# A change to a kernel

A Trainium2 kernel in Tile for eight cores. Each change is traced through the code before it is run; then its result is given, and at the end why.

## The inputs

From the reference program:

~~~python
kernel_name = 'mk_macaron_d1_jaxref_r8_3f96a9'
~~~

The reference program's inputs, by name, type and shape, before any split over the cores:

~~~text
L0_attn_x: bfloat16 [2, 1024, 128]
L0_attn_W_in: bfloat16 [128, 128]
L0_attn_W_k: bfloat16 [256, 128]
L0_attn_W_v: bfloat16 [256, 128]
L0_attn_W_q: bfloat16 [256, 128]
L0_attn_W_beta: bfloat16 [256, 128]
L0_attn_b_beta: bfloat16 [8, 32]
L0_attn_W_out: bfloat16 [128, 256]
L0_ffn_centroids: bfloat16 [64, 128]
L0_ffn_expert_biases: bfloat16 [64]
L0_ffn_Ws_up: bfloat16 [128, 64]
L0_ffn_Ws_down: bfloat16 [64, 128]
L0_ffn_W_up: bfloat16 [64, 128, 64]
L0_ffn_W_down: bfloat16 [64, 64, 128]
~~~

## The kernel

This version passes the check below.

~~~python
import contextlib
from concourse import mybir
import concourse.bass as bass
from concourse.masks import make_identity
F32 = mybir.dt.float32
BF = mybir.dt.bfloat16
AF = mybir.ActivationFunctionType
OP = mybir.AluOpType
AX = mybir.AxisListType
D = 128
E = 64
NP = E // 2
TOK = 256
HALO = 64
GS = 16
W = HALO - GS
DECAY = 0.85
L = 32
C = TOK // L
T = TOK + HALO
NS = W + L
SEAM = 1.5 * 2.0 ** -7
def input_shard_spec():
    return {}
class Ctx:
    pass
def load_consts(g):
    nc, cp = g.nc, g.cp
    ins = g.ins
    g.eps = cp.tile([128, 1], F32, name="eps")
    nc.vector.memset(g.eps[:], 1e-5)
    g.junk = cp.tile([128, 1], F32, name="junk")
    g.identf = cp.tile([128, 128], F32, name="identf")
    make_identity(nc, g.identf[:])
    g.ident = cp.tile([128, 128], BF, name="ident")
    nc.vector.tensor_copy(g.ident[:], g.identf[:])
    preload(g, AF.Sqrt, g.eps)
def preload(g, func, after):
    g.nc.scalar.activation(g.junk[:1], after[:1, :1], func, scale=0.0)
def load_weights(g):
    nc, cp, ins = g.nc, g.cp, g.ins
    g.wup = cp.tile([128, E, 64], BF, name="wup")
    g.wdn = cp.tile([128, 2, NP // 2, D], BF, name="wdn")
    g.cent = cp.tile([64, D], BF, name="cent")
    g.brep = cp.tile([128, E], BF, name="brep")
    g.wsup = cp.tile([128, 128], BF, name="wsup")
    g.wsdn = cp.tile([128, D], BF, name="wsdn")
    def up(eng, lo, hi):
        eng.dma_start(out=g.wup[:, lo:hi, :], in_=ins["L0_ffn_W_up"][lo:hi, :, :].rearrange("e d f -> d e f"))
    def down(eng, a, lo, hi):
        src = ins["L0_ffn_W_down"][32 * a:32 * a + 32, :, :].rearrange("e (i r) d -> (e i) r d", i=4)
        eng.dma_start(out=g.wdn[:, a, lo:hi, :], in_=src[:, lo:hi, :])
    nc.gpsimd.memset(g.wsup[:, 64:], 0.0)
    nc.gpsimd.memset(g.wsdn[64:], 0.0)
    nc.scalar.dma_start(out=g.cent[:], in_=ins["L0_ffn_centroids"][:, :])
    nc.scalar.dma_start(out=g.brep[:], in_=ins["L0_ffn_expert_biases"][:].unsqueeze(0).to_broadcast([128, E]))
    nc.scalar.dma_start(out=g.wsup[:, :64], in_=ins["L0_ffn_Ws_up"][:, :])
    up(nc.scalar, 0, 8)
    nc.gpsimd.dma_start(out=g.wsdn[:64], in_=ins["L0_ffn_Ws_down"][:, :])
    up(nc.sync, 8, 20)
    up(nc.sync, 20, 32)
    for r in (0, 8):
        down(nc.sync, 0, r, r + 8)
    up(nc.sync, 32, 48)
    up(nc.sync, 48, 64)
    for r in (0, 8):
        down(nc.sync, 1, r, r + 8)
def load_attention_weights(g):
    nc, cp, ins = g.nc, g.cp, g.ins
    g.wnat = {}
    for n, ch in (("W_in", 1), ("W_k", 2), ("W_q", 2), ("W_v", 2), ("W_beta", 2)):
        t = cp.tile([128, ch, D], BF, name="nat_" + n)
        nc.sync.dma_start(out=t[:], in_=ins["L0_attn_" + n][:, :].rearrange("(c p) d -> p c d", p=128))
        g.wnat[n] = t
    g.wonat = cp.tile([128, 256], BF, name="nat_wo")
    nc.sync.dma_start(out=g.wonat[:], in_=ins["L0_attn_W_out"][:, :])
    g.bb = cp.tile([1, 256], BF, name="bb")
    nc.sync.dma_start(out=g.bb[:], in_=ins["L0_attn_b_beta"][:, :].rearrange("h n -> (h n)").unsqueeze(0))
def build_consts(g):
    nc, cp = g.nc, g.cp
    t = g.irep0 = cp.tile([128, 32], F32, name="irep0")
    nc.vector.tensor_reduce(t[:], g.identf[:].rearrange("p (u i) -> p i u", u=4), axis=AX.X, op=OP.add)
    g.irep = cp.tile([128, 4, 32], BF, name="irep")
    nc.vector.tensor_copy(g.irep[:], t[:].unsqueeze(1).to_broadcast([128, 4, 32]))
def build_masks(g):
    nc, cp = g.nc, g.cp
    t2 = cp.tile([128, 4], F32, name="cmask0")
    nc.vector.tensor_reduce(t2[:], g.identf[:].rearrange("p (a c x) -> p c a x", a=4, c=4), axis=AX.XY, op=OP.add)
    g.cmask = cp.tile([128, 4, 32], BF, name="cmask")
    nc.vector.tensor_copy(g.cmask[:], t2[:].unsqueeze(2).to_broadcast([128, 4, 32]))
def build_key_masks(g):
    nc, cp = g.nc, g.cp
    g.ksc = cp.tile([128, 1], F32, name="ksc")
    nc.vector.tensor_reduce(g.ksc[:], g.identf[:].rearrange("p (b x) -> p b x", x=8)[:, :, 0:4], axis=AX.XY, op=OP.add,
                            negate=True)
    g.kmask = cp.tile([128, 4, 32], BF, name="kmask")
    nc.vector.tensor_scalar(g.kmask[:], g.cmask[:], g.ksc[:], None, op0=OP.mult)
def build_rest(g):
    nc, cp = g.nc, g.cp
    g.bones = cp.tile([128, 128], BF, name="bones")
    nc.gpsimd.memset(g.bones[:], 0.0)
    for u in range(4):
        nc.gpsimd.memset(g.bones[32 * u:32 * u + 32, 32 * u:32 * u + 32], 1.0)
    g.bonesf = cp.tile([128, 128], F32, name="bonesf")
    nc.gpsimd.tensor_copy(g.bonesf[:], g.bones[:])
    g.onesf = cp.tile([128, 128], F32, name="onesf")
    nc.gpsimd.memset(g.onesf[:], 1.0)
    g.ones = cp.tile([1, 128], BF, name="ones")
    nc.gpsimd.memset(g.ones[:], 1.0)
    hmt = cp.tile([128, 8], F32, name="hmt")
    nc.gpsimd.memset(hmt[:], 1.0)
    nc.gpsimd.memset(hmt[:, 0:8:4], 0.0)
    g.hm = cp.tile([128, 1], F32, name="hm")
    pv = nc.gpsimd.partition_id()
    nc.gpsimd.tensor_copy(g.hm[:], hmt[:, bass.ds(pv, 1)])
    rk = cp.tile([128, 32], F32, name="rk")
    for i in range(32):
        nc.gpsimd.memset(rk[:, i:i + 1], -DECAY ** (GS - 1 - i) if i < GS else 0.0)
    nc.gpsimd.tensor_tensor(rk[:], rk[:], g.irep0[:], op=OP.mult)
    g.rk = rk
def build_weights(g):
    g.gw = g.cp.tile([128, 1], F32, name="gw")
    g.nc.vector.tensor_reduce(g.gw[:], g.rk[:], axis=AX.X, op=OP.add)
def alloc_scan(g):
    nc, cp = g.nc, g.cp
    NB, G = T // L, C // 2
    def zeroed(shape, name, eng):
        t = cp.tile(shape, BF, name=name)
        dims = "abcde"[:len(shape) - 1]
        eng.memset(t[:].rearrange("p %s -> p (%s)" % (" ".join(dims), " ".join(dims))).bitcast(F32), 0.0)
        return t
    g.KQ = zeroed([128, L, NB, 2, 8], "KQ", nc.gpsimd)
    g.VT = zeroed([128, L, NB, 2, 8], "VT", nc.gpsimd)
    g.DR = [[zeroed([128, 128], "DR%d_%d" % (q, k), nc.gpsimd) for k in range(3)] for q in range(G)]
    g.DH = [zeroed([128, L + 1, 128], "DH%d" % q, nc.gpsimd) for q in range(G)]
    g.xstart = [cp.tile([128, 128], BF, name="xst%d" % q) for q in range(G)]
    g.xend = [cp.tile([128, 128], BF, name="xen%d" % q) for q in range(G)]
def transpose_weight(g, bank, n):
    src = g.wnat[n]
    ch = src.shape[1]
    t = g.wT[n] = g.cp.tile([128, ch * 128], BF, name="T_" + n)
    p = bank(BF)
    for c in range(ch):
        g.nc.tensor.transpose(p[:, c * 128:c * 128 + 128], src[:, c, :], g.ident[:])
    yield 1
    g.nc.vector.tensor_copy(t[:], p[:, :ch * 128])
def transpose_w_out(g, bank):
    nc, cp = g.nc, g.cp
    wrep = cp.tile([128, 4, 2, 2, 32], BF, name="wrep")
    g.worep = cp.tile([128, 4, D], BF, name="worep")
    for c in range(2):
        yield 1
        nc.vector.tensor_copy(wrep[:, :, c], g.wonat[:].rearrange("p (h u i) -> p u h i", h=2, u=4))
        yield 1
    for h in range(0, 4, 2):
        p = bank(BF)
        for k in range(2):
            nc.tensor.transpose(p[:, k * 128:k * 128 + 128], wrep[:, h + k].rearrange("p c h i -> p (c h i)"), g.ident[:])
        yield 1
        nc.vector.tensor_copy(g.worep[:, h:h + 2, :].rearrange("p h d -> p (h d)"), p[:, :256])
        yield 1
def later(fn, *args):
    yield 1
    fn(*args)
def ln_stats(g, sb, xt, sizes):
    nc = g.nc
    k = len(sizes)
    mv = sb.tile([128, k, 2], F32, name="ln_mv", tag="ln_mv", bufs=1)
    rs = sb.tile([128, k], F32, name="ln_rs", tag="ln_rs", bufs=1)
    if min(sizes) < 128:
        nc.vector.memset(mv[:], 1.0)
    sts = [sb.tile([128, 6], F32, name="ln_st") for _ in sizes]
    for i, n in enumerate(sizes):
        nc.vector.bn_stats(sts[i][:n], xt[i][:n])
    for i, n in enumerate(sizes):
        nc.vector.bn_aggr(mv[:n, i, :], sts[i][:n])
    nc.scalar.activation(rs[:], mv[:, :, 1], AF.Sqrt, bias=g.eps[:])
    preload(g, AF.Silu, rs)
    ri = sb.tile([128, k], F32, name="ln_ri", tag="ln_ri", bufs=1)
    nc.vector.reciprocal(ri[:], rs[:])
    return mv, ri
def layernorm(g, sb, xt, sizes, outs):
    mv, ri = ln_stats(g, sb, xt, sizes)
    for i, n in enumerate(sizes):
        g.nc.vector.tensor_scalar(outs[i][:n], xt[i][:n], mv[:n, i, 0:1], ri[:n, i:i + 1], op0=OP.subtract, op1=OP.mult)
def ffn(g, src, dst, sizes, tagp, then=None, mid={}, ph_bufs=2, ahead=4, warm=0, ordered=False):
    nc, tc = g.nc, g.tc
    offs = [sum(sizes[:i]) for i in range(len(sizes))]
    tiles = list(enumerate(sizes))
    TT = sum(sizes)
    wide = len(sizes) > 2
    with tc.sbuf_pool(name=tagp + "sb", bufs=1) as sb1, tc.sbuf_pool(name=tagp + "wk", bufs=3) as sb, \
            tc.psum_pool(name=tagp + "py", bufs=1) as py, tc.psum_pool(name=tagp + "pw", bufs=1) as pw, \
            tc.psum_pool(name=tagp + "ph", bufs=ph_bufs) as p1, \
            contextlib.nullcontext() if ordered else tc.manual_schedule(engines={
                mybir.EngineType.PE, mybir.EngineType.DVE, mybir.EngineType.Activation}):
        def bank(dt=F32):
            return pw.tile([128, 512 if dt == F32 else 1024], dt, name="wb", tag="wb", bufs=3)
        if wide:
            yT = py.tile([128, TT], F32, name="yT")
        else:
            ys = [py.tile([128, D], F32, name="y%d" % i) for i in range(len(sizes))]
        def junk(n):
            for _ in range(n):
                nc.tensor.matmul((yT if wide else ys[0])[:, :128], lhsT=g.ident[:], rhs=g.ident[:], start=True, stop=True)
        xdt, idt = (BF, g.ident) if wide else (F32, g.identf)
        xT = sb1.tile([128, TT], F32, name="xT")
        xnT = sb1.tile([128, TT], BF, name="xnT")
        cwT = sb1.tile([128, 2, TT], BF, name="cwT")
        s2 = sb1.tile([128, len(sizes)], F32, name="s2")
        nc.vector.memset(s2[:], 1.0)
        pt = bank(xdt)
        for i, n in tiles:
            nc.tensor.transpose(pt[:, offs[i]:offs[i] + n], src[i][:n], idt[:n, :n])
        nc.scalar.copy(xT[:], pt[:, :TT])
        junk(warm)
        pa = bank()
        for i, n in tiles:
            nc.tensor.matmul(pa[:n, E * i:E * i + E], lhsT=xT[:, offs[i]:offs[i] + n], rhs=g.centT[:], start=True, stop=True)
        mv, ri = ln_stats(g, sb, src, sizes)
        xns = [sb1.tile([128, D], BF, name="xn%d" % i) for i in range(len(sizes))]
        for i, n in tiles:
            nc.vector.tensor_scalar(xns[i][:n], src[i][:n], mv[:n, i, 0:1], ri[:n, i:i + 1], op0=OP.subtract, op1=OP.mult)
        hri = sb1.tile([128, len(sizes)], F32, name="hri")
        nc.vector.tensor_scalar(hri[:], ri[:], 0.5, None, op0=OP.mult)
        pt = bank(BF)
        for i, n in tiles:
            nc.tensor.transpose(pt[:, offs[i]:offs[i] + n], xns[i][:n], g.ident[:n, :n])
        nc.scalar.copy(xnT[:], pt[:, :TT])
        bis, ths = [], []
        for i, n in tiles:
            bi = sb.tile([128, E], F32, name="bi")
            nc.vector.scalar_tensor_tensor(bi[:n], pa[:n, E * i:E * i + E], ri[:n, i:i + 1], g.brep[:n], op0=OP.mult, op1=OP.add)
            bis.append(bi)
        for i, n in tiles:
            th = sb.tile([128, E], F32, name="th")
            nc.scalar.activation(th[:n], pa[:n, E * i:E * i + E], AF.Tanh, scale=hri[:n, i:i + 1])
            ths.append(th)
        m8s, rps, mks, w2s = ([sb.tile([128, k], F32, name=nm) for _ in sizes]
                              for nm, k in (("m8", 8), ("rp", E), ("mk", E), ("w2", E)))
        for i, n in tiles:
            nc.vector.max(m8s[i][:n], bis[i][:n])
        for i, n in tiles:
            nc.vector.match_replace(out=rps[i][:n], in_to_replace=m8s[i][:n], in_values=bis[i][:n], imm_value=-3.0e38)
        for i, n in tiles:
            nc.vector.tensor_tensor(mks[i][:n], rps[i][:n], bis[i][:n], op=OP.not_equal)
        for i, n in tiles:
            nc.vector.scalar_tensor_tensor(w2s[i][:n], ths[i][:n], 1.0, mks[i][:n], op0=OP.add, op1=OP.mult, accum_out=s2[:n, i:i + 1])
        r2 = sb.tile([128, len(sizes)], F32, name="r2", bufs=1)
        nc.vector.tensor_scalar(r2[:], s2[:], 2e-8, None, op0=OP.add)
        nc.vector.reciprocal(r2[:], r2[:])
        def expert_weights(a, wait=False):
            cws = []
            if wait:
                yield 1
            for i, n in tiles:
                cw = sb.tile([128, 32, 4], BF, name="cw")
                nc.vector.tensor_scalar(cw[:n], w2s[i][:n, 32 * a:32 * a + 32].unsqueeze(2).to_broadcast([n, 32, 4]),
                                        r2[:n, i:i + 1], None, op0=OP.mult)
                cws.append(cw)
            yield 1
            pc = bank(BF)
            for i, n in tiles:
                nc.tensor.transpose(pc[:, offs[i]:offs[i] + n], cws[i][:n].rearrange("p e i -> p (e i)"), g.ident[:n, :n])
            yield 1
            nc.vector.tensor_copy(cwT[:, a, :], pc[:, :TT])
        def down(w, hw, start, stop):
            if wide:
                nc.tensor.matmul(yT[:], lhsT=w, rhs=hw, start=start, stop=stop)
            else:
                for i, n in tiles:
                    nc.tensor.matmul(ys[i][:n], lhsT=hw[:, offs[i]:offs[i] + n], rhs=w, start=start, stop=stop)
        groups = list(range(-2, NP, 2))
        hs = {}
        def first(p):
            ph = p1.tile([128, 2, 512 if wide else TT], F32, name="ph", tag="ph")
            k = 1 if p < 0 else 2
            for c in range(k):
                a, r = divmod(p + c, NP // 2)
                w = g.wsup[:] if p < 0 else g.wup[:, 32 * a:32 * a + 32, :].rearrange("d e (i r) -> d (e i) r", i=4)[:, :, r]
                nc.tensor.matmul(ph[:, c, :TT], lhsT=w, rhs=xnT[:], start=True, stop=True)
            h = hs[p] = sb1.tile([128, k, TT], BF, name="h%d" % p)
            nc.scalar.activation(h[:], ph[:, :k, :TT], AF.Silu)
        def second(p):
            if p < 0:
                down(g.wsdn[:], hs[p][:, 0], True, False)
                return
            a, r = divmod(p, NP // 2)
            hw = sb.tile([128, 2, TT], BF, name="hw")
            nc.vector.tensor_tensor(hw[:], hs[p][:], cwT[:, a, :].unsqueeze(1).to_broadcast([128, 2, TT]), op=OP.mult)
            for c in range(2):
                down(g.wdn[:, a, r + c, :], hw[:, c], False, p + c == NP - 1)
        side = []
        for k in range(len(groups) + ahead):
            if k in mid:
                side.append(mid[k](bank))
            if k == ahead + 2:
                side.append(expert_weights(1, True))
            if k < len(groups):
                first(groups[k])
            if k == ahead - 1:
                for _ in expert_weights(0):
                    pass
            side = [x for x in side if next(x, None) is not None]
            if k >= ahead:
                second(groups[k - ahead])
            side = [x for x in side if next(x, None) is not None]
        if then:
            preload(g, then, hs[groups[-1]][:, 0])
        if wide:
            ysb = sb1.tile([128, TT], F32, name="ysb")
            nc.vector.tensor_copy(ysb[:], yT[:])
            ys = [bank()[:, :D] for _ in sizes]
            for i, n in tiles:
                nc.tensor.transpose(ys[i][:n], ysb[:, offs[i]:offs[i] + n], g.identf[:])
        for i, n in tiles:
            nc.vector.scalar_tensor_tensor(dst[i][:n], ys[i][:n], 0.5, src[i][:n], op0=OP.mult, op1=OP.add)
def warm_up(g, bank, n):
    for _ in range(n):
        g.nc.tensor.matmul(bank[:], lhsT=g.ident[:], rhs=g.wup[:, 0:8, :].rearrange("p e f -> p (e f)"), start=True, stop=True)
def attention(g, xt, sizes):
    nc, tc = g.nc, g.tc
    offs = [sum(sizes[:i]) for i in range(len(sizes))]
    NB = T // L
    G = C // 2
    with tc.sbuf_pool(name="at", bufs=1) as a1, tc.sbuf_pool(name="atw", bufs=2) as aw:
        KQ, VT, DH, DR = g.KQ, g.VT, g.DH, g.DR
        brep = a1.tile([128, L, NB, 64], BF, name="betarep")
        KN2 = a1.tile([128, NS, 128], BF, name="KN2")
        xnT = a1.tile([128, T], BF, name="axnT")
        xpT = a1.tile([128, 1 + T + L - 1], BF, name="axpT")
        xps = a1.tile([128, L, NB], BF, name="axps")
        nc.gpsimd.memset(xpT[:], 0.0)
        xp = xpT[:, 1:1 + T]
        bd = nc.dram_tensor("beta_d", [4, T, 64], BF)
        AHEAD = 8
        def window(t, s):
            b, r = divmod(s, L)
            return t[:, r, b:b + C, :, :].rearrange("p c h x -> p (c h x)")
        with tc.psum_pool(name="ap0", bufs=8) as p0:
            def bank(dt=F32):
                return p0.tile([128, 512 if dt == F32 else 1024], dt, name="bk", tag="bk")
            xns = [aw.tile([128, D], BF, name="axn%d" % i, bufs=1) for i in range(len(sizes))]
            mv, ri = ln_stats(g, aw, xt, sizes)
            for i, n in enumerate(sizes):
                (nc.gpsimd if i == 2 else nc.vector).tensor_scalar(xns[i][:n], xt[i][:n], mv[:n, i, 0:1], ri[:n, i:i + 1],
                                                                   op0=OP.subtract, op1=OP.mult)
            px = bank()
            for i, n in enumerate(sizes):
                o = offs[i]
                pt = bank(BF)
                nc.tensor.transpose(pt[:, :n], xns[i][:n], g.ident[:n, :n])
                (nc.scalar.copy if i == 2 else nc.vector.tensor_copy)(xnT[:, o:o + n] if i == 0 else xnT[:, HALO + i - 1:T:2], pt[:, :n])
            nc.tensor.matmul(px[:, :T], lhsT=g.wT["W_in"][:], rhs=xnT[:], start=True, stop=True)
            nc.scalar.activation(xp[:, :HALO], px[:, :HALO], AF.Silu, scale=g.hm[:])
            nc.scalar.activation(xp[:, HALO:], px[:, HALO:T], AF.Silu)
            nc.vector.tensor_copy(xps[:].rearrange("p s b -> p b s"), xpT[:, 1 + GS:1 + GS + T].rearrange("p (b s) -> p b s", s=L))
            cs = [slice(hh * 128, hh * 128 + 128) for hh in range(2)]
            ss = aw.tile([128, 3, 8], F32, name="ss", bufs=1)
            nc.gpsimd.memset(ss[:], 1.0)
            order = tc.manual_schedule(engines={mybir.EngineType.PE, mybir.EngineType.DVE, mybir.EngineType.Activation,
                                                mybir.EngineType.Pool})
            order.__enter__()
            pk = [bank() for _ in sizes]
            kt = [aw.tile([128, 256], BF, name="kt%d" % i, bufs=1) for i in range(len(sizes))]
            for i, n in enumerate(sizes):
                nc.tensor.matmul(pk[i][:n, :256], lhsT=xp[:, offs[i]:offs[i] + n], rhs=g.wT["W_k"][:], start=True, stop=True)
                sq = aw.tile([128, 256], F32, name="sq", bufs=3)
                nc.scalar.activation(sq[:n], pk[i][:n, :256], AF.Square)
                nc.vector.tensor_reduce(ss[:n, i, :], sq[:n].rearrange("p (h j) -> p h j", h=8), axis=AX.X, op=OP.add)
            def blocks(dst, src, eng, us=range(4)):
                for u in us:
                    r = slice(32 * u, 32 * u + 32)
                    eng(dst(u)[r].rearrange("p s b -> p b s"), src[r].rearrange("p (b s) -> p b s", s=L))
            act, dve, pool = nc.scalar.copy, nc.vector.tensor_copy, nc.gpsimd.tensor_copy
            xf = xps[:].rearrange("p s b -> p (s b)")
            pbs = []
            for o in range(0, T, 128):
                n = min(128, T - o)
                pb = bank()
                nc.tensor.matmul(pb[:n, :256], lhsT=g.ones[:, :n], rhs=g.bb[:], start=True, stop=False)
                nc.tensor.matmul(pb[:n, :256], lhsT=xf[:, o:o + n], rhs=g.wT["W_beta"][:], start=False, stop=True)
                pbs.append((o, n, pb))
            def beta(o, n, pb):
                tb = aw.tile([128, 256], F32, name="tb", bufs=3)
                nc.scalar.activation(tb[:n], pb[:n, :256], AF.Tanh, scale=0.5)
                bt = aw.tile([128, 4, 2, 32], BF, name="bt", bufs=3)
                nc.vector.tensor_scalar(bt[:n].rearrange("p u h i -> p h u i"), tb[:n].rearrange("p (h u i) -> p h u i", h=2, u=4),
                                        0.5, 0.5, op0=OP.mult, op1=OP.add)
                nc.sync.dma_start(out=bd[:, o:o + n, :].rearrange("u t x -> t u x"), in_=bt[:n].rearrange("p u h i -> p u (h i)"))
                bl = brep[:].rearrange("p s b x -> p (s b) x")
                for lo, hi in ((0, 10), (10, 40), (40, 128)) if o == 0 else ((o, o + n),):
                    src = bd[:, lo:hi, :].rearrange("u t x -> u (t x)").unsqueeze(1).to_broadcast([4, 32, (hi - lo) * 64])
                    nc.sync.dma_start(out=bl[:, lo:hi, :].rearrange("p t x -> p (t x)"), in_=src)
            beta(*pbs[0])
            rn = aw.tile([128, 3, 8], F32, name="rn", bufs=1)
            preload(g, AF.Sqrt, sq)
            nc.scalar.activation(rn[:], ss[:], AF.Sqrt)
            preload(g, AF.Silu, rn[:, 0])
            pvs = []
            for hh in range(2):
                pv = bank()
                nc.tensor.matmul(pv[:, :T], lhsT=g.wT["W_v"][:, cs[hh]], rhs=xpT[:, 1 + GS:1 + GS + T], start=True, stop=True)
                pvs.append(pv[:, :T])
            def v_blocks(hh, eng, us):
                blocks(lambda u: VT[:, :, :, hh, u], pvs[hh], eng, us)
            vs = aw.tile([128, T], BF, name="vs", bufs=1)
            nc.vector.tensor_copy(vs[:], pvs[0])
            blocks(lambda u: VT[:, :, :, 0, u], vs[:], pool)
            v_blocks(1, dve, (0,))
            ra = aw.tile([128, 3, 8], F32, name="ra", bufs=1)
            nc.vector.tensor_scalar(ra[:], rn[:], -1.0, -1e-6, op0=OP.mult, op1=OP.add)
            nc.vector.reciprocal(ra[:], ra[:])
            for i, n in enumerate(sizes):
                nc.vector.tensor_tensor(kt[i][:n].rearrange("p (h j) -> p h j", h=8), pk[i][:n, :256].rearrange("p (h j) -> p h j", h=8),
                                        ra[:n, i, :].unsqueeze(2).to_broadcast([n, 8, 32]), op=OP.mult)
            for k in (1, 2):
                beta(*pbs[k])
            v_blocks(1, act, (2, 3))
            pkT = [bank(BF) for _ in range(2)]
            for hh in range(2):
                nc.tensor.transpose(pkT[hh][:, T:T + GS], DR[0][0][:GS, :], g.ident[:GS, :GS])
            for i, n in enumerate(sizes):
                for hh in range(2):
                    nc.tensor.transpose(pkT[hh][:, offs[i]:offs[i] + n], kt[i][:n, cs[hh]], g.ident[:n, :n])
            pgv = []
            for i, n in enumerate(sizes):
                pv = bank()
                nc.tensor.matmul(pv[:n, :256], lhsT=xp[:, offs[i]:offs[i] + n], rhs=g.wT["W_v"][:], start=True, stop=True)
                pgv.append(pv)
            gv = []
            for i, n in enumerate(sizes):
                t = aw.tile([128, 256], BF, name="gv%d" % i, bufs=1)
                nc.scalar.activation(t[:n], pgv[i][:n, :256], AF.Copy, scale=g.gw[:n])
                gv.append(t)
            for hh in range(2):
                blocks(lambda u: KQ[:, :, :, hh, u], pkT[hh][:, GS:GS + T], dve)
            pkf = bank()
            for hh in range(2):
                pq = bank()
                nc.tensor.matmul(pq[:, :T], lhsT=g.wT["W_q"][:, cs[hh]], rhs=xpT[:, GS:GS + T], start=True, stop=True)
                blocks(lambda u: KQ[:, :, :, hh, 4 + u], pq[:, :T], act)
            v_blocks(1, dve, (1,))
            X0 = a1.tile([128, G, 2, 2, 32], BF, name="X0")
            X = [X0[:, q].rearrange("p c h i -> p (c h i)") for q in range(G)]
            warm_up(g, pkf, 3)
            for row, cs_ in enumerate(((0, 2, 6), (1, 3, 7), (4,), (5,))):
                pg = bank()
                for k, c in enumerate(cs_):
                    tok = L * c
                    i = 0 if tok < HALO else 1 + (tok - HALO) // 128
                    r = slice(tok - offs[i], tok - offs[i] + 32)
                    for h in range(8):
                        hh, u = divmod(h, 4)
                        nc.tensor.matmul(pg[32 * u:32 * u + 32, 64 * k + 32 * hh:64 * k + 32 * hh + 32], lhsT=kt[i][r, 32 * h:32 * h + 32],
                                         rhs=gv[i][r, 32 * h:32 * h + 32], start=True, stop=True)
                for k, n in ((0, 2), (2, 1)) if len(cs_) == 3 else ((0, 1),):
                    q, cl = divmod(cs_[k], 2)
                    nc.scalar.copy(X0[:, q:q + n, cl].rearrange("p q h i -> p q (h i)"),
                                   pg[:, 64 * k:64 * (k + n)].rearrange("p (q x) -> p q x", q=n))
            warm_up(g, pkf, 3)
            pkn = pkf[:].bitcast(BF)
            for s in range(AHEAD):
                nc.tensor.transpose(pkn[:, s * 128:s * 128 + 128], window(KQ, s), g.ident[:])
            for s, n, eng in ((0, 4, dve), (4, 4, dve)):
                eng(KN2[:, s:s + n, :].rearrange("p s x -> p (s x)"), pkn[:, s * 128:(s + n) * 128])
            order.__exit__(None, None, None)
        cell = a1.tile([128, 2, 4, C, L], BF, name="cell")
        xstart, xend = g.xstart, g.xend
        with tc.psum_pool(name="pu", bufs=1) as pu, tc.psum_pool(name="pr", bufs=3) as pr, \
                tc.psum_pool(name="pm", bufs=1) as pm, tc.sbuf_pool(name="xs", bufs=2) as xs:
            def kn_transpose(s0, n):
                pk = pm.tile([128, n, 128], BF, name="pkn", tag="pm")
                for s in range(s0, s0 + n):
                    nc.tensor.transpose(pk[:, s - s0, :], window(KQ, s), g.ident[:])
                return s0, n, pk
            def kn_evacuate(s0, n, pk):
                if s0 < W:
                    nc.scalar.copy(KN2[:, s0:s0 + n, :], pk[:])
                else:
                    nc.scalar.activation(KN2[:, s0:s0 + n, :], pk[:], AF.Copy, scale=g.ksc[:])
            def cell_tile(pool=pm):
                return pool.tile([128, 8, C, 2, 4], F32, name="pto", tag="pm")
            def cell_mm(pt, s0, lo, hi):
                for s in range(s0 + lo, s0 + hi):
                    for q in range(G):
                        idq = g.ident[:, 32 * q:32 * q + 32].rearrange("p (a x) -> p a x", x=8)[:, :, 4:8]
                        nc.tensor.matmul(pt[:, s - s0, 2 * q:2 * q + 2].rearrange("p c h u -> p (c h u)"),
                                         lhsT=DH[q][:, s + 1, :], rhs=idq, start=True, stop=True)
            def cell_act(s0, n, pt):
                sil = g.sil = aw.tile([128, n, C, 2, 4], BF, name="sil")
                nc.scalar.activation(sil[:].rearrange("p s c h u -> p (s c h u)"), pt[:].rearrange("p s c h u -> p (s c h u)"), AF.Silu)
                for hh in range(2):
                    nc.vector.tensor_tensor(cell[:, hh, :, :, s0:s0 + n].rearrange("p u c s -> p s c u"),
                                            pt[:, :, :, hh, :], sil[:, :, :, hh, :], op=OP.mult)
            cells, done = {}, (0, 0)
            Rt, bst, dlt = {}, {}, {}
            def v_mm(s, q):
                R = pr.tile([128, 128], F32, name="R", tag="R")
                Rt[s, q] = R
                if s < NS:
                    nc.tensor.matmul(R[:], lhsT=window(VT, s), rhs=g.irep[:].rearrange("p c i -> p (c i)"),
                                     start=True, stop=False)
            def front(s, q):
                rows = slice(32 * q, 32 * q + 32)
                R = Rt.pop((s, q))
                nc.tensor.matmul(R[:], lhsT=window(KQ, s), rhs=X[q], start=s == NS, stop=True)
                if s < NS:
                    bs = xs.tile([128, 2, 64], BF, name="bs%d" % q)
                    b, r = divmod(s, L)
                    (nc.gpsimd if q % 2 == 0 else nc.vector).tensor_tensor(
                        bs[:], X[q].rearrange("p (c x) -> p c x", c=2), brep[:, r, b + 2 * q:b + 2 * q + 2, :], op=OP.mult)
                    bst[s, q] = bs
                dl = DH[q][:, s - W, :] if s >= W else DR[q][s % 3][:]
                nc.vector.tensor_tensor(dl[rows], R[rows, :], (g.cmask if s >= W else g.kmask)[rows].rearrange("p c i -> p (c i)"), op=OP.mult)
                dlt[s, q] = dl
            Ut = {}
            def back_b(s, q):
                if s == NS:
                    return
                bs = bst.pop((s, q))
                U = pu.tile([128, 128], F32, name="U%d" % q)
                nc.tensor.matmul(U[:], lhsT=g.ident[:], rhs=bs[:].rearrange("p c x -> p (c x)"), start=True, stop=False)
                Ut[s, q] = U
            def back(s, q):
                dl = dlt.pop((s, q))
                if s == NS:
                    return
                U = Ut.pop((s, q))
                nc.tensor.matmul(U[:], lhsT=KN2[:, s, :], rhs=dl, start=False, stop=True)
                xn = xstart[q] if s == W - 1 else xend[q] if s == NS - 1 else xs.tile([128, 128], BF, name="X%d" % q)
                nc.scalar.activation(xn[:], U[:], AF.Tanh)
                X[q] = xn[:]
            ticks = [(s, q) for s in range(NS + 1) for q in range(G)]
            with tc.manual_schedule(engines={mybir.EngineType.PE, mybir.EngineType.DVE, mybir.EngineType.Activation,
                                             mybir.EngineType.Pool}):
                v_mm(*ticks[0])
                for n in range(len(ticks) + 2):
                    q = n % G
                    prev = ticks[n - 2] if n >= 2 else None
                    if q == 0 and n < len(ticks):
                        front(*ticks[n])
                    if prev:
                        back_b(*prev)
                    kn = q == 3 and n // G + AHEAD < NS
                    if kn:
                        kn = kn_transpose(n // G + AHEAD, 1)
                    if prev and q >= 2:
                        back(*prev)
                    if kn:
                        kn_evacuate(*kn)
                    if q > 0 and n < len(ticks):
                        front(*ticks[n])
                    if prev and q < 2:
                        back(*prev)
                    if n + 1 < len(ticks):
                        v_mm(*ticks[n + 1])
                    m = n - G * (NS - AHEAD + 1)
                    if m >= 0 and m % 2 == 0:
                        blk, part = divmod(m // 2, 8)
                        if blk < 2 and 8 * blk + part + W < n // G - 1:
                            if part == 0:
                                cells[blk] = cell_tile()
                            cell_mm(cells[blk], 8 * blk, part, part + 1)
                            done = blk, part + 1
                            if part == 7 and n + G < len(ticks):
                                cell_act(8 * blk, 8, cells.pop(blk))
                blk, part = done
                if blk in cells:
                    if part < 8:
                        cell_mm(cells[blk], 8 * blk, part, 8)
                    cell_act(8 * blk, 8, cells.pop(blk))
        with tc.psum_pool(name="pc", bufs=3) as pc, \
                tc.manual_schedule(engines={mybir.EngineType.PE, mybir.EngineType.DVE, mybir.EngineType.Activation}):
            for blk in range(blk + 1, L // 8):
                pt = cell_tile(pc)
                cell_mm(pt, 8 * blk, 0, 8)
                cell_act(8 * blk, 8, pt)
            preload(g, AF.Sqrt, g.sil[:, 0, 0, 0])
        with tc.psum_pool(name="pyo", bufs=1) as pyo:
            for tt in range(2):
                yo = pyo.tile([128, D], F32, name="yo%d" % tt)
                for h in range(8):
                    hh, u = divmod(h, 4)
                    nc.tensor.matmul(yo[:], lhsT=cell[:, hh, u].rearrange("p c s -> p (c s)")[:, tt:TOK:2],
                                     rhs=g.worep[:, u, :], start=h == 0, stop=h == 7)
                nc.vector.tensor_tensor(xt[1 + tt][:], xt[1 + tt][:], yo[:], op=OP.add)
def seam_errors(g, ends):
    nc, sb = g.nc, g.cp
    gp = nc.gpsimd
    end = sb.tile([128, 8, 64], F32, name="end")
    dif = sb.tile([128, 8, 64], F32, name="dif")
    pp = gp.partition_id()
    for q in range(4):
        n = 2 if q < 3 else 1
        gp.tensor_copy(end[:, 2 * q + 1:2 * q + 1 + n, :].rearrange("p a f -> p (a f)"), g.xend[q][:, :64 * n])
    gp.tensor_scalar(end[:, 0], ends[:, bass.ds((pp + 7) % 8, 1), :].rearrange("p a f -> p (a f)"), g.hm[:], None, op0=OP.mult)
    for q in range(4):
        gp.tensor_tensor(dif[:, 2 * q:2 * q + 2].rearrange("p a f -> p (a f)"), g.xstart[q][:],
                         end[:, 2 * q:2 * q + 2].rearrange("p a f -> p (a f)"), op=OP.subtract)
    gp.tensor_tensor(dif[:], dif[:], dif[:], op=OP.mult)
    gp.tensor_scalar(end[:], end[:], SEAM, None, op0=OP.mult)
    gp.tensor_tensor(end[:], end[:], end[:], op=OP.mult)
    gp.tensor_tensor(dif[:], dif[:], end[:], op=OP.subtract)
    v = dif[:].rearrange("p c (h i) -> p (c h) i", h=2)
    k = 16
    while k:
        gp.tensor_tensor(v[:, :, 0:k], v[:, :, 0:k], v[:, :, k:2 * k], op=OP.add)
        k //= 2
    return v[:, :, 0]
def seam_flag(g, bank, dsum, flag):
    nc, sb = g.nc, g.cp
    pe = bank()
    nc.tensor.matmul(pe[:, :16], lhsT=g.bonesf[:], rhs=dsum, start=True, stop=True)
    yield 1
    worst = sb.tile([128, 1], F32, name="worst")
    nc.vector.tensor_reduce(worst[:], pe[:, :16], axis=AX.X, op=OP.max)
    over = sb.tile([128, 1], F32, name="over")
    nc.vector.tensor_scalar(over[:], worst[:], 0.0, None, op0=OP.is_gt)
    yield 1
    pe = bank()
    nc.tensor.matmul(pe[:, :1], lhsT=g.onesf[:], rhs=over[:], start=True, stop=True)
    yield 1
    nc.vector.tensor_scalar(flag, pe[:, :1], 0.5, None, op0=OP.is_gt)
def sequential(g, of):
    nc, tc, ins = g.nc, g.tc, g.ins
    NT, H = 2048, 256
    xf = ins["L0_attn_x"][:, :, :].rearrange("b t d -> (b t) d")
    x1d = nc.dram_tensor("x1_d", [NT, D], F32)
    kqd = nc.dram_tensor("kq_d", [NT, 2, H], F32)
    with tc.sbuf_pool(name="sqs", bufs=1) as sp:
        vb = sp.tile([128, 2, 2, NT], F32, name="vb")
        sqT = sp.tile([128, 2, NT], F32, name="sqT")
        S = sp.tile([128, 4, 32], F32, name="S")
        woT = sp.tile([128, 2, D], F32, name="woT")
        bbc = sp.tile([128, 2], F32, name="bbc")
        wof = sp.tile([128, 256], F32, name="wof")
        nc.vector.tensor_copy(wof[:], g.wonat[:])
        with tc.psum_pool(name="sq0", bufs=2) as ps:
            for hh in range(2):
                p = ps.tile([128, 128], F32, name="pwo")
                nc.tensor.transpose(p[:], wof[:, hh * 128:hh * 128 + 128], g.identf[:])
                nc.vector.tensor_copy(woT[:, hh, :], p[:])
                pb = ps.tile([128, 1], F32, name="pbb")
                nc.tensor.matmul(pb[:], lhsT=g.bb[:, hh * 128:hh * 128 + 128], rhs=g.ones[:, :1], start=True, stop=True)
                nc.vector.tensor_scalar(bbc[:, hh:hh + 1], pb[:], 0.5, None, op0=OP.mult)
        def load(sb, src, r, dt):
            ts = []
            for i in range(2):
                t = sb.tile([128, D], F32, name="lx%d" % i)
                if dt == F32:
                    nc.sync.dma_start(out=t[:], in_=src[bass.ds(r * 256 + 128 * i, 128), :])
                else:
                    b = sb.tile([128, D], dt, name="lb%d" % i)
                    nc.sync.dma_start(out=b[:], in_=src[bass.ds(r * 256 + 128 * i, 128), :])
                    nc.vector.tensor_copy(t[:], b[:])
                ts.append(t)
            return ts
        with tc.For_i(0, 8, 1) as r, tc.sbuf_pool(name="sq1", bufs=1) as sb:
            xt = load(sb, xf, r, BF)
            ffn(g, xt, xt, [128, 128], "s1")
            for i in range(2):
                nc.sync.dma_start(out=x1d[bass.ds(r * 256 + 128 * i, 128), :], in_=xt[i][:])
            xns = [sb.tile([128, D], BF, name="sxn%d" % i) for i in range(2)]
            layernorm(g, sb, xt, [128, 128], xns)
            xnT = sb.tile([128, 256], BF, name="sxnT")
            xpT = sb.tile([128, 256], BF, name="sxpT")
            with tc.psum_pool(name="sq1p", bufs=1) as ps:
                for i in range(2):
                    pt = ps.tile([128, 128], BF, name="spt")
                    nc.tensor.transpose(pt[:], xns[i][:], g.ident[:])
                    nc.vector.tensor_copy(xnT[:, 128 * i:128 * i + 128], pt[:])
                px = ps.tile([128, 256], F32, name="spx")
                nc.tensor.matmul(px[:], lhsT=g.wT["W_in"][:], rhs=xnT[:], start=True, stop=True)
                nc.scalar.activation(xpT[:], px[:], AF.Silu)
                for hh in range(2):
                    cs = slice(hh * 128, hh * 128 + 128)
                    pv = ps.tile([128, 256], F32, name="spv")
                    nc.tensor.matmul(pv[:], lhsT=g.wT["W_v"][:, cs], rhs=xpT[:], start=True, stop=True)
                    nc.vector.tensor_copy(vb[:, 0, hh, bass.ds(r * 256, 256)], pv[:])
                    pb = ps.tile([128, 256], F32, name="spb")
                    nc.tensor.matmul(pb[:], lhsT=g.wT["W_beta"][:, cs], rhs=xpT[:], start=True, stop=True)
                    th = sb.tile([128, 256], F32, name="sth%d" % hh)
                    nc.scalar.activation(th[:], pb[:], AF.Tanh, scale=0.5, bias=bbc[:, hh:hh + 1])
                    nc.vector.tensor_scalar(vb[:, 1, hh, bass.ds(r * 256, 256)], th[:], 0.5, 0.5, op0=OP.mult, op1=OP.add)
                for i in range(2):
                    kq = sb.tile([128, 2, H], F32, name="skq%d" % i)
                    pk = ps.tile([128, 256], F32, name="spk")
                    nc.tensor.matmul(pk[:], lhsT=xpT[:, 128 * i:128 * i + 128], rhs=g.wT["W_k"][:], start=True, stop=True)
                    ksq = sb.tile([128, 256], F32, name="sksq%d" % i)
                    nc.scalar.activation(ksq[:], pk[:], AF.Square)
                    nr = sb.tile([128, 8], F32, name="snr%d" % i)
                    nc.vector.tensor_reduce(nr[:], ksq[:].rearrange("p (h j) -> p h j", h=8), axis=AX.X, op=OP.add)
                    nc.scalar.activation(nr[:], nr[:], AF.Sqrt)
                    nc.vector.tensor_scalar(nr[:], nr[:], 1e-6, None, op0=OP.add)
                    nc.vector.reciprocal(nr[:], nr[:])
                    nc.vector.tensor_tensor(kq[:, 0, :].rearrange("p (u h j) -> p h u j", u=4, h=2),
                                            pk[:].rearrange("p (h u j) -> p h u j", u=4, h=2),
                                            nr[:].rearrange("p (h u) -> p h u", h=2).unsqueeze(3).to_broadcast([128, 2, 4, 32]), op=OP.mult)
                    pq = ps.tile([128, 256], F32, name="spq")
                    nc.tensor.matmul(pq[:], lhsT=xpT[:, 128 * i:128 * i + 128], rhs=g.wT["W_q"][:], start=True, stop=True)
                    nc.vector.tensor_copy(kq[:, 1, :].rearrange("p (u h j) -> p h u j", u=4, h=2),
                                          pq[:].rearrange("p (h u j) -> p h u j", u=4, h=2))
                    nc.sync.dma_start(out=kqd[bass.ds(r * 256 + 128 * i, 128), :, :], in_=kq[:])
        nc.vector.memset(S[:], 0.0)
        TB = 16
        with tc.For_i(0, 1024, TB) as t0, tc.sbuf_pool(name="sq2", bufs=1) as sb, tc.sbuf_pool(name="sq3", bufs=2) as wk:
            KQ = sb.tile([128, 2, TB, 2, 2, 32], F32, name="sKQ")
            for u in range(4):
                for b in range(2):
                    for w in range(2):
                        src = kqd[bass.ds(t0 + b * 1024, TB), w, :].rearrange("t (u x) -> t u x", u=4)[:, u, :]
                        nc.sync.dma_start(out=KQ[32 * u:32 * u + 32, b, :, w].rearrange("p t h j -> p t (h j)"),
                                          in_=src.unsqueeze(0).to_broadcast([32, TB, 64]))
            vbl = sb.tile([128, 2, TB, 2, 2], F32, name="vbl")
            for w in range(2):
                for b in range(2):
                    for hh in range(2):
                        nc.vector.tensor_copy(vbl[:, w, :, b, hh], vb[:, w, hh, bass.ds(t0 + b * 1024, TB)])
            sq = sb.tile([128, TB, 4], F32, name="ssq")
            for t in range(TB):
                kn, q = (KQ[:, :, t, w, :, :] for w in range(2))
                v, be = (vbl[:, w, t, :, :].rearrange("p b h -> p (b h)") for w in range(2))
                m = wk.tile([128, 4, 32], F32, name="sm")
                m4 = m[:].rearrange("p (b h) j -> p b h j", b=2)
                S4 = S[:].rearrange("p (b h) j -> p b h j", b=2)
                nc.vector.tensor_tensor(m4, S4, kn, op=OP.mult)
                dl = wk.tile([128, 4], F32, name="sdl")
                nc.vector.tensor_reduce(dl[:], m[:], axis=AX.X, op=OP.add)
                nc.vector.tensor_tensor(dl[:], v, dl[:], op=OP.subtract)
                nc.vector.tensor_tensor(m4, kn, dl[:].rearrange("p (b h) -> p b h", b=2).unsqueeze(3).to_broadcast([128, 2, 2, 32]), op=OP.mult)
                nc.vector.tensor_tensor(S[:], S[:], be.unsqueeze(2).to_broadcast([128, 4, 32]), op=OP.mult)
                nc.vector.tensor_tensor(S[:], S[:], m[:], op=OP.add)
                nc.scalar.activation(S[:], S[:], AF.Tanh)
                m2 = wk.tile([128, 4, 32], F32, name="sm2")
                nc.vector.tensor_tensor(m2[:].rearrange("p (b h) j -> p b h j", b=2), S4, q, op=OP.mult)
                nc.vector.tensor_reduce(sq[:, t, :], m2[:], axis=AX.X, op=OP.add)
            for b in range(2):
                for hh in range(2):
                    nc.vector.tensor_copy(sqT[:, hh, bass.ds(t0 + b * 1024, TB)], sq[:, :, 2 * b + hh])
        with tc.For_i(0, 8, 1) as r, tc.sbuf_pool(name="sq4", bufs=1) as sb:
            xt = load(sb, x1d, r, F32)
            ce = sb.tile([128, 2, 256], F32, name="sce")
            for hh in range(2):
                nc.scalar.activation(ce[:, hh, :], sqT[:, hh, bass.ds(r * 256, 256)], AF.Silu)
                nc.vector.tensor_tensor(ce[:, hh, :], ce[:, hh, :], sqT[:, hh, bass.ds(r * 256, 256)], op=OP.mult)
            with tc.psum_pool(name="sq4p", bufs=1) as ps:
                for i in range(2):
                    yo = ps.tile([128, D], F32, name="syo%d" % i)
                    for hh in range(2):
                        nc.tensor.matmul(yo[:], lhsT=ce[:, hh, 128 * i:128 * i + 128], rhs=woT[:, hh, :], start=hh == 0, stop=hh == 1)
                    nc.vector.tensor_tensor(xt[i][:], xt[i][:], yo[:], op=OP.add)
            ffn(g, xt, xt, [128, 128], "s2")
            for i in range(2):
                o = sb.tile([128, D], BF, name="so%d" % i)
                nc.vector.tensor_copy(o[:], xt[i][:])
                nc.sync.dma_start(out=of[bass.ds(r * 256 + 128 * i, 128), :], in_=o[:])
def kernel(tc, ins, outs):
    nc = tc.nc
    g = Ctx()
    g.nc, g.tc, g.ins = nc, tc, ins
    out = outs[0]
    with tc.sbuf_pool(name="const", bufs=1) as cp:
        g.cp = cp
        pid = nc.sync.partition_id()
        xf = ins["L0_attn_x"][:, :, :].rearrange("b t d -> (b t) d")
        xb0 = cp.tile([128, D], BF, name="xb0")
        xb1 = cp.tile([128, 2, D], BF, name="xb1")
        xb = [xb0[:], xb1[:, 0, :], xb1[:, 1, :]]
        hoff = ((pid + 7) % 8) * TOK + TOK - HALO
        nc.sync.dma_start(out=xb1[:], in_=xf[bass.ds(pid * 256, 256), :].rearrange("(p t) d -> p t d", t=2))
        nc.sync.dma_start(out=xb0[:HALO], in_=xf[bass.ds(hoff, HALO), :])
        order = tc.manual_schedule(engines={mybir.EngineType.PE, mybir.EngineType.DVE, mybir.EngineType.Activation,
                                            mybir.EngineType.Pool})
        order.__enter__()
        load_consts(g)
        load_weights(g)
        sizes = [HALO, 128, 128]
        xt = [cp.tile([128, D], F32, name="xt%d" % i) for i in range(3)]
        g.centT = cp.tile([128, E], F32, name="centT")
        with tc.psum_pool(name="pw", bufs=1) as ps:
            cm = cp.tile([64, 1], F32, name="cm")
            nc.vector.tensor_reduce(cm[:], g.cent[:], axis=AX.X, op=OP.add, negate=True)
            centc = cp.tile([64, D], F32, name="centc")
            nc.vector.tensor_scalar(cm[:], cm[:], 1.0 / D, None, op0=OP.mult)
            nc.vector.tensor_scalar(centc[:], g.cent[:], cm[:], None, op0=OP.add)
            pcn = ps.tile([128, 64], F32, name="pcn", tag="tr")
            pj = ps.tile([128, 128], F32, name="pj")
            for _ in range(12):
                nc.tensor.matmul(pj[:], lhsT=g.ident[:], rhs=g.ident[:], start=True, stop=True)
            nc.tensor.transpose(pcn[:], centc[:], g.identf[:64, :64])
            nc.scalar.copy(g.centT[:], pcn[:])
        load_attention_weights(g)
        g.wT = {}
        mid = {5: lambda bank: later(build_consts, g), 6: lambda bank: later(build_masks, g),
               7: lambda bank: later(build_key_masks, g), 8: lambda bank: later(build_rest, g),
               9: lambda bank: later(alloc_scan, g), 18: lambda bank: later(build_weights, g),
               16: lambda bank: transpose_w_out(g, bank)}
        for k, n in zip((11, 12, 13, 14, 15), ("W_in", "W_k", "W_q", "W_v", "W_beta")):
            mid[k] = lambda bank, n=n: transpose_weight(g, bank, n)
        ffn(g, xb, xt, sizes, "f1", AF.Sqrt, mid, warm=4, ordered=True)
        order.__exit__(None, None, None)
        attention(g, xt, sizes)
        every = cp.tile([128, 8, 2 * D + 8], BF, name="every")
        ends = cp.tile([128, 8, 64], BF, name="ends")
        with tc.collective(replica_groups=[list(range(8))], shared_outs=[every[:], ends[:]], sems=2) as cc:
            recv, recv2 = cc.sems
            cc.remote_dma_broadcast_einops(ends[:], g.xend[3][:, 64:], remote_sem=recv2, repeat="R p f -> S p R f")
            mine = cp.tile([128, 2 * D + 8], BF, name="mine")
            nc.gpsimd.memset(mine[:, 2 * D:], 0.0)
            cc.wait_inc(recv2, 16, acquire=[ends[:]])
            dsum = seam_errors(g, ends)
            ffn(g, xt[1:], [mine[:, i * D:(i + 1) * D] for i in range(2)], sizes[1:], "f2",
                mid={13: lambda bank: seam_flag(g, bank, dsum, mine[:, 2 * D:2 * D + 1])}, ph_bufs=3, ahead=5, warm=4)
            cc.remote_dma_broadcast_einops(every[:], mine[:], remote_sem=recv, repeat="R p f -> S p R f")
            cc.wait_inc(recv, 16, acquire=[every[:]])
        of = out[:, :, :].rearrange("b t d -> (b t) d")
        nc.sync.dma_start(out=of.rearrange("(r p t) d -> p r (t d)", r=8, t=2), in_=every[:, :, :2 * D])
        redo = cp.tile([1, 1], mybir.dt.int32, name="redo")
        nc.vector.tensor_reduce(redo[:], every[:1, :, 2 * D:2 * D + 1], axis=AX.XY, op=OP.max)
        with tc.If(nc.values_load(redo[:], min_val=0, max_val=1) > 0):
            sequential(g, of)
~~~

## The check

Each version is built for the chip and then run in the instruction-level simulator with its race detector on. The run must end, and the outputs must be finite and agree with the reference within bounds. A version can fail by a data race, a semaphore race, a deadlock, NaN or inf, wrong values, a read of memory that it has not written, or a refusal by the build. The simulator fills memory that was never written with NaN and refuses most reads of bytes that still belong to an earlier tile. Tile gives a tile its slot at its first write; tiles of one tag take their slots in the order in which the code first writes them, while other ready work may be reordered; a deadlock over slots is found when the kernel is built.

## Change 1, to the kernel above

~~~diff
--- before.py
+++ after.py
@@ -169,7 +169,7 @@
     rs = sb.tile([128, k], F32, name="ln_rs", tag="ln_rs", bufs=1)
     if min(sizes) < 128:
         nc.vector.memset(mv[:], 1.0)
-    sts = [sb.tile([128, 6], F32, name="ln_st") for _ in sizes]
+    sts = [sb.tile([128, 6], F32, name="ln_st", bufs=3) for _ in sizes]
     for i, n in enumerate(sizes):
         nc.vector.bn_stats(sts[i][:n], xt[i][:n])
     for i, n in enumerate(sizes):
@@ -340,7 +340,11 @@
         with tc.psum_pool(name="ap0", bufs=8) as p0:
             def bank(dt=F32):
                 return p0.tile([128, 512 if dt == F32 else 1024], dt, name="bk", tag="bk")
+            order = tc.manual_schedule(engines={mybir.EngineType.PE, mybir.EngineType.DVE, mybir.EngineType.Activation,
+                                                mybir.EngineType.Pool})
+            order.__enter__()
             xns = [aw.tile([128, D], BF, name="axn%d" % i, bufs=1) for i in range(len(sizes))]
+            warm_up(g, bank(), 5)
             mv, ri = ln_stats(g, aw, xt, sizes)
             for i, n in enumerate(sizes):
                 (nc.gpsimd if i == 2 else nc.vector).tensor_scalar(xns[i][:n], xt[i][:n], mv[:n, i, 0:1], ri[:n, i:i + 1],
@@ -358,9 +362,6 @@
             cs = [slice(hh * 128, hh * 128 + 128) for hh in range(2)]
             ss = aw.tile([128, 3, 8], F32, name="ss", bufs=1)
             nc.gpsimd.memset(ss[:], 1.0)
-            order = tc.manual_schedule(engines={mybir.EngineType.PE, mybir.EngineType.DVE, mybir.EngineType.Activation,
-                                                mybir.EngineType.Pool})
-            order.__enter__()
             pk = [bank() for _ in sizes]
             kt = [aw.tile([128, 256], BF, name="kt%d" % i, bufs=1) for i in range(len(sizes))]
             for i, n in enumerate(sizes):
@@ -381,6 +382,13 @@
                 nc.tensor.matmul(pb[:n, :256], lhsT=g.ones[:, :n], rhs=g.bb[:], start=True, stop=False)
                 nc.tensor.matmul(pb[:n, :256], lhsT=xf[:, o:o + n], rhs=g.wT["W_beta"][:], start=False, stop=True)
                 pbs.append((o, n, pb))
+                if o:
+                    continue
+                pvs = []
+                for hh in range(2):
+                    pv = bank()
+                    nc.tensor.matmul(pv[:, :T], lhsT=g.wT["W_v"][:, cs[hh]], rhs=xpT[:, 1 + GS:1 + GS + T], start=True, stop=True)
+                    pvs.append(pv[:, :T])
             def beta(o, n, pb):
                 tb = aw.tile([128, 256], F32, name="tb", bufs=3)
                 nc.scalar.activation(tb[:n], pb[:n, :256], AF.Tanh, scale=0.5)
@@ -397,11 +405,6 @@
             preload(g, AF.Sqrt, sq)
             nc.scalar.activation(rn[:], ss[:], AF.Sqrt)
             preload(g, AF.Silu, rn[:, 0])
-            pvs = []
-            for hh in range(2):
-                pv = bank()
-                nc.tensor.matmul(pv[:, :T], lhsT=g.wT["W_v"][:, cs[hh]], rhs=xpT[:, 1 + GS:1 + GS + T], start=True, stop=True)
-                pvs.append(pv[:, :T])
             def v_blocks(hh, eng, us):
                 blocks(lambda u: VT[:, :, :, hh, u], pvs[hh], eng, us)
             vs = aw.tile([128, T], BF, name="vs", bufs=1)
~~~

### Trace

1. The diff, in order.
 - `ln_stats`: the tag `ln_st` gets an explicit `bufs=3`. It touches SBUF tiles of [128, 6] F32, 24 bytes per partition, in every pool passed as `sb`.
 - `attention`: `tc.manual_schedule` over PE, DVE, Activation and Pool is entered before `xns`, and the later entry is removed.
 - `warm_up(g, bank(), 5)` is added: one more PSUM tile of tag `bk`, with five matmuls.
 - The two `pv` matmuls move into the `pb` loop, after its trip `o == 0`. The old block is removed. This alters the order of first writes in tag `bk`.

2. `ln_st`. Does the fixed order need the third slot? DVE runs `bn_stats` for i = 0, 1, 2 and only then `bn_aggr` for 0, 1, 2. Pool `atw` has a default of 2. With two slots in program order, the third `bn_stats` would wait for a release by `bn_aggr` 0, which stands behind it on the same engine. With `bufs=3` the three tiles take slots 0, 1, 2 and nothing waits. In `ffn` the pool `wk` already has 3. In `sequential`, `sq1` goes from 1 to 3 slots, two tiles used. The growth is one or two tiles of 24 bytes plus padding.

3. Other tags now under fixed order. `ln_mv`, `ln_rs` and `ln_ri` have `bufs=1` and `attention` calls `ln_stats` once, so each is first written once in `atw`. `axn0..2`, `ss` and `kt0..2` are distinct names with one tile each. `sq` has 3 slots and three trips. `tb` and `bt` have 3 slots for three `beta` calls. No tag waits for a later release.

4. Schedule scope. Is there a nested or unbalanced schedule? `kernel` calls its own `order.__exit__` before `attention(g, xt, sizes)`. Inside, `order.__enter__()` occurs once and `order.__exit__(None, None, None)` once, at the end of the `ap0` block. `ln_stats`, `blocks`, `beta` and `warm_up` open no schedule. The scope is balanced.

5. Can the fixed order of the newly covered lines cycle across engines? DVE: `mv` memset, `bn_stats`, `bn_aggr`, reciprocal, two `tensor_scalar`, copies for pt0 and pt1, then `xps`. ACT: Sqrt, preload, copy of pt2, two Silu. Pool: `tensor_scalar` for i = 2, then `memset(ss)`. PE: five warm matmuls, three transposes, `W_in`. Every data dependency points back in program order: Sqrt needs `bn_aggr`, reciprocal needs Sqrt, transposes need `xns`, Silu needs `px`. Such edges cannot close a cycle; only slots could.

6. `warm_up` operands. The parameter named `bank` receives the tile from `bank()`, [128, 512] F32, one 2 KiB bank. The rhs `g.wup[:, 0:8, :]` is 8 × 64 = 512 columns of BF and lhsT is `g.ident`, [128, 128] BF. The PSUM page of the Trainium skill limits one matmul to 512 fp32 columns in one bank; this fills it exactly. `up(nc.scalar, 0, 8)` writes those `wup` columns and `load_consts` writes `ident`, both under those names before `f1`. Each matmul has `start=True`, so no bit state carries over. Nobody reads the bank, so stale contents are never consumed.

7. The first use of pool `ap0` overlaps the banks of the closed `f1` pools. Could the early warm matmul catch the final read of `ys` in `f1`? The dependency tracking makes the new tile wait for the old accessors, and those DVE instructions stand earlier than anything they could need from the warm matmuls. The wait ends.

8. Slots of `bk` by first write, taken in rotation: warm 0, pt0 1, pt1 2, pt2 3, px 4 (called before the pts, written after), pk0 5, pk1 6, pk2 7. Then pb0 takes 0 after the warm matmuls, which are on the same PE queue and have no reader. pv0 takes 1, released by the DVE copy of pt0; pv1 takes 2, released by the copy of pt1; pb1 takes 3, released by the ACT copy of pt2; pb2 takes 4, released by the Silus on px. All those releases precede in program order.

9. Does the peak exceed 8? After pb2 the live tiles are pk0, pk1, pk2, pb0, pv0, pv1, pb1, pb2: exactly eight. The next first write is `pkT[0]`. Before it the text has `beta(*pbs[0])`, the `vs` copy that ends pv0, the `kt` multiplications that end the pks, and `beta` for 1 and 2. So seven tiles are released, and only pv1 remains for `v_blocks(1, dve, (1,))`.

10. Does pv1 block a later tile? In rotation: pkT0 5, pkT1 6, pgv0 7, pgv1 0, pgv2 1, then `pq` for hh = 0 gets slot 2, that of pv1. Its release is a DVE read that stands later in the text, after the `KQ` copies from `pkT`. The PE matmul for pq0 waits on DVE; DVE needs the `pkT` transposes, already ahead on PE, and its own earlier work. Nothing in front of that `v_blocks` on DVE reads pq0. The ACT part of pv1, us (2, 3), precedes the ACT reads of pq. So this is a delay, no cycle. Taken from a free pool, another slot may serve. Afterwards pq1 takes 3, pkf 4, and pg takes 5, 6, 7, 0, all released by earlier reads.

11. The moved `pv` block. At o = 0, `if o: continue` is skipped and `pvs` is built with two entries; at o = 128 and 256 the continue leaves it alone. The inner loop changes `hh` and `pv`, but `o` and `n` are reassigned per trip and `(o, n, pb)` is appended first. `v_blocks` takes `hh` as a parameter and every later `pv` is assigned anew.

12. Reads of the moved matmuls. `xpT[:, 17:337]` lies inside 352 columns; the Pool memset covers all and the Silus write 1..320, both before `pk`. `g.wT["W_v"]` and `cs` exist by then. The output is 320 fp32 = 1280 bytes, inside one bank, and is a separate bank from the open `pb` pair: pb0's pair closes before pv0 starts. Thus no `start` clears another group's bits.

13. pv1 is read by DVE and ACT. The PSUM page says two engines on one bank and quadrant collide, reads included. The reads are of one tile, whose same-bank accesses between engines are serialized by the dependency tracking, and the move changes neither reader.

14. Pool and DVE on LayerNorm: i = 2 on Pool reads `xt[2]`, `mv`, `ri` in SBUF only, after tracked waits. `ss` is set by Pool before the DVE reductions into it.

15. Forecast. No fault was found. The riskiest new access is the earlier first write of pv0 and pv1 with all eight banks live; it closes because `vs`, `kt` and the `beta` calls release seven before `pkT`, and the `ln_st` cycle is closed by `bufs=3`. The version is expected to pass.

Verdict before the run: it passes the check (chance of passing: 90 in 100).

### Result

The version passed the check.

## Why change 1 passed

A near version deadlocked:

~~~text
concourse.bass_interp.DeadlockException: Deadlock detected!
Tile ln_st_649 (needed by I-652, InstBNStats from kernel.py::174) is waiting for a slot of tag 'ln_st' (without tag= or offset=, a tile's tag is its name) of pool 'atw' (bufs=2); all of that tag's slots are held by ln_st_647, ln_st_648.
If the tiles on a line above must be live at the same time, raise bufs= for their tag or give some of them another tag.
Core 0, ins I-653, InstBNStatsAggregate from kernel.py::176 deadlocked waiting for instruction I-652, InstBNStats from kernel.py::174 to start in instruction I-653
[cut]
~~~

From that version to this one:

~~~diff
--- before.py
+++ after.py
@@ -170,5 +170,5 @@
     if min(sizes) < 128:
         nc.vector.memset(mv[:], 1.0)
-    sts = [sb.tile([128, 6], F32, name="ln_st") for _ in sizes]
+    sts = [sb.tile([128, 6], F32, name="ln_st", bufs=3) for _ in sizes]
     for i, n in enumerate(sizes):
         nc.vector.bn_stats(sts[i][:n], xt[i][:n])
~~~

The most fragile place is the three `ln_st` tiles. `order.__enter__()` now stands before `ln_stats(g, aw, xt, sizes)`, so DVE keeps its written order: three `nc.vector.bn_stats`, then three `nc.vector.bn_aggr`. A tile is released only by its `bn_aggr`. The pool is `tc.sbuf_pool(name="atw", bufs=2)` and `sizes` has three entries. With two slots the third `bn_stats` waits for a `bn_aggr` that stands behind it on the same engine. `bufs=3` on the tag gives each tile its own slot.

The near version differs in that argument alone, and its message names this cycle: `ln_st_649` waits while `ln_st_647` and `ln_st_648` hold all slots of tag `ln_st` in pool 'atw' (bufs=2), and the aggregate I-653 waits for I-652 to start.

The kernel before the change had the same two slots and the same lines. There the schedule was entered only after `nc.gpsimd.memset(ss[:], 1.0)`, so Tile was free to put the first `bn_aggr` ahead of the third `bn_stats`.

The rule is that, where one engine in a fixed order does both the first writes and the releases of a tag, the tag needs as many slots as tiles are first written before the first release. It follows from the code and the slot rule stated with the check, and the message confirms it.

On a chip. No chip run of this version is shown, and a pass in the simulator leaves that open.

The trace in hindsight. Step 2 decided it: it derived the two-slot cycle and closed it with `bufs=3`, which is what the near version's message shows. Steps 8 and 10 rested on a guess, that tag `bk` takes its slots in rotation; step 10 allows for a free pool itself. The pass settles the open doubts over slots: steps 3, 5 and 10 found no other cycle, and none appeared in the run. Step 15 names another access as the riskiest and mentions `ln_st` after it, while the one failure shown is `ln_st`.

To carry over. When a fixed-order schedule is extended over code that Tile could reorder before, compare for each tag in it the tiles first written before the first release with that tag's `bufs` in the pool that the caller passes.
